# Multi-head attention schedule: probability-times-value matmuls split per head pair and emitted with a fixed lag behind the score matmuls

A Trainium2 kernel in raw Bass, reviewed for correctness before it was run.

## The reference

~~~python
import numpy as np
import jax
import jax.numpy as jnp
def _softmax(x, axis=-1):
    return jax.nn.softmax(x, axis=axis)
def _gelu(x):
    return jax.nn.gelu(x, approximate=True)
def _silu(x):
    return jax.nn.silu(x)
def _sigmoid(x):
    return jax.nn.sigmoid(x)
def _layernorm(x, axis=-1, eps=1e-05):
    m = jnp.mean(x, axis=axis, keepdims=True)
    v = jnp.var(x, axis=axis, keepdims=True)
    return (x - m) / jnp.sqrt(v + eps)
def _scatter_add(tgt, idx, src, axis=0):
    return tgt.at[idx].add(src)
def _segment_sum(src, seg, n):
    return jax.ops.segment_sum(src, seg, n)
kernel_name = 'mk_macaron_d1_jaxref_r8_ae5a44'
def setup_inputs(seed: int=0):
    np.random.seed(seed)
    _w = jnp.asarray
    def _L0_attn_setup():
        import jax, jax.numpy as jnp
        import numpy as np
        B, T, D = (2, 256, 128)
        H = 16
        HD = D // H
        DL = 64
        NR = 64
        EPS = 1.1920929e-07
        def _rms_norm(x, w):
            ms = jnp.mean(jnp.square(x), axis=-1, keepdims=True)
            return x * jax.lax.rsqrt(ms + EPS) * w
        key = jax.random.key(seed)
        ks = jax.random.split(key, 10)
        s = 0.02
        return {'x': jax.random.normal(ks[0], (B, T, D), dtype=jnp.float32), 'W_DQ': jax.random.normal(ks[1], (DL, HD), dtype=jnp.float32) * s, 'W_UQ': jax.random.normal(ks[2], (HD, DL), dtype=jnp.float32) * s, 'W_DKV': jax.random.normal(ks[3], (2 * DL, HD), dtype=jnp.float32) * s, 'W_UKV': jax.random.normal(ks[4], (2 * HD, 2 * DL), dtype=jnp.float32) * s, 'W_QR': jax.random.normal(ks[5], (NR, HD), dtype=jnp.float32) * s, 'W_KR': jax.random.normal(ks[6], (NR, HD), dtype=jnp.float32) * s, 'W_O': jax.random.normal(ks[7], (HD, HD), dtype=jnp.float32) * s, 'q_norm_w': jnp.ones((HD,), dtype=jnp.float32), 'k_norm_w': jnp.ones((HD,), dtype=jnp.float32)}
    _L0_attn_in = _L0_attn_setup()
    def _L0_ffn_setup():
        import jax, jax.numpy as jnp
        import numpy as np
        DIM = 128
        DEPTH = 2
        HEADS = 8
        DIM_HEAD = 64
        WINDOW = 64
        INNER = HEADS * DIM_HEAD
        HID = int(DIM * 4 * 2 / 3)
        B, N = (2, 1024)
        QK_SCALE = 8.0
        def shift_token(t):
            t1, t2 = jnp.split(t, 2, axis=-1)
            t2 = jnp.pad(t2, ((0, 0), (1, 0), (0, 0)))[:, :-1]
            return jnp.concatenate([t1, t2], axis=-1)
        def l2norm(t):
            return t / jnp.clip(jnp.linalg.norm(t, axis=-1, keepdims=True), 1e-12)
        def rotate_half(x):
            x1, x2 = jnp.split(x, 2, axis=-1)
            return jnp.concatenate([-x2, x1], axis=-1)
        def rotary_xpos(q, k):
            n = q.shape[-2]
            half_idx = jnp.arange(0, DIM_HEAD, 2, dtype=jnp.float32)
            inv_freq = 1.0 / 10000.0 ** (half_idx / DIM_HEAD)
            t = jnp.arange(n, dtype=jnp.float32)
            freqs = t[:, None] * inv_freq[None, :]
            freqs = jnp.concatenate([freqs, freqs], axis=-1)
            base = (half_idx + 0.4 * DIM_HEAD) / (1.4 * DIM_HEAD)
            power = (t - n // 2) / float(WINDOW // 2)
            scale = base[None, :] ** power[:, None]
            scale = jnp.concatenate([scale, scale], axis=-1)
            cos, sin = (jnp.cos(freqs), jnp.sin(freqs))
            q = q * cos * scale + rotate_half(q) * sin * scale
            k = k * cos / scale + rotate_half(k) * sin / scale
            return (q, k)
        def local_attention(q, k, v):
            b, h, n, d = q.shape
            w = n // WINDOW
            bq = q.reshape(b, h, w, WINDOW, d) * QK_SCALE
            bk = k.reshape(b, h, w, WINDOW, d)
            bv = v.reshape(b, h, w, WINDOW, d)
            def look_around(t):
                p = jnp.pad(t, ((0, 0), (0, 0), (1, 0), (0, 0), (0, 0)))
                return jnp.concatenate([p[:, :, :w], p[:, :, 1:]], axis=3)
            bk, bv = (look_around(bk), look_around(bv))
            bt = jnp.arange(n).reshape(w, WINDOW)
            btp = jnp.pad(bt, ((1, 0), (0, 0)), constant_values=-1)
            btk = jnp.concatenate([btp[:w], btp[1:]], axis=1)
            sim = jnp.einsum('bhwid,bhwjd->bhwij', bq, bk)
            i = bt[:, :, None]
            j = btk[:, None, :]
            mask = (i < j) | (i > j + WINDOW) | (j == -1)
            sim = jnp.where(mask, -jnp.finfo(sim.dtype).max, sim)
            attn = jax.nn.softmax(sim, axis=-1)
            out = jnp.einsum('bhwij,bhwjd->bhwid', attn, bv)
            return out.reshape(b, h, n, d)
        def _layer(x, wqkv, qs, ksc, wo, lg, lb, w1, b1, w2, b2):
            b, n, _ = x.shape
            h = shift_token(x)
            qkv = h @ wqkv
            q, k, v = jnp.split(qkv, 3, axis=-1)
            to_heads = lambda t: t.reshape(b, n, HEADS, DIM_HEAD).transpose(0, 2, 1, 3)
            q, k, v = (to_heads(q), to_heads(k), to_heads(v))
            q = l2norm(q) * qs
            k = l2norm(k) * ksc
            q, k = rotary_xpos(q, k)
            o = local_attention(q, k, v)
            o = o.transpose(0, 2, 1, 3).reshape(b, n, INNER)
            x = x + o @ wo
            h = shift_token(x)
            mu = h.mean(-1, keepdims=True)
            var = h.var(-1, keepdims=True)
            h = (h - mu) / jnp.sqrt(var + 1e-05) * lg + lb
            h = h @ w1 + b1
            a, g = jnp.split(h, 2, axis=-1)
            h = a * jax.nn.gelu(g, approximate=False)
            x = x + h @ w2 + b2
            return x
        key = jax.random.key(seed)
        ks = jax.random.split(key, 6)
        return {'x': jax.random.normal(ks[0], (B, N, DIM), jnp.float32), 'wqkv': jax.random.normal(ks[1], (DEPTH, DIM, 3 * INNER), jnp.float32) * 0.02, 'q_scale': jnp.ones((DEPTH, DIM_HEAD), jnp.float32), 'k_scale': jnp.ones((DEPTH, DIM_HEAD), jnp.float32), 'wo': jax.random.normal(ks[2], (DEPTH, INNER, DIM), jnp.float32) * 0.02, 'ln_g': jnp.ones((DEPTH, DIM), jnp.float32), 'ln_b': jnp.zeros((DEPTH, DIM), jnp.float32), 'w1': jax.random.normal(ks[3], (DEPTH, DIM, 2 * HID), jnp.float32) * 0.02, 'b1': jnp.zeros((DEPTH, 2 * HID), jnp.float32), 'w2': jax.random.normal(ks[4], (DEPTH, HID, DIM), jnp.float32) * 0.02, 'b2': jnp.zeros((DEPTH, DIM), jnp.float32)}
    _L0_ffn_in = _L0_ffn_setup()
    _d = {'L0_attn_x': _L0_attn_in['x'], 'L0_attn_W_DQ': _L0_attn_in['W_DQ'], 'L0_attn_W_UQ': _L0_attn_in['W_UQ'], 'L0_attn_W_DKV': _L0_attn_in['W_DKV'], 'L0_attn_W_UKV': _L0_attn_in['W_UKV'], 'L0_attn_W_QR': _L0_attn_in['W_QR'], 'L0_attn_W_KR': _L0_attn_in['W_KR'], 'L0_attn_W_O': _L0_attn_in['W_O'], 'L0_attn_q_norm_w': _L0_attn_in['q_norm_w'], 'L0_attn_k_norm_w': _L0_attn_in['k_norm_w'], 'L0_ffn_wqkv': _L0_ffn_in['wqkv'], 'L0_ffn_q_scale': _L0_ffn_in['q_scale'], 'L0_ffn_k_scale': _L0_ffn_in['k_scale'], 'L0_ffn_wo': _L0_ffn_in['wo'], 'L0_ffn_ln_g': _L0_ffn_in['ln_g'], 'L0_ffn_ln_b': _L0_ffn_in['ln_b'], 'L0_ffn_w1': _L0_ffn_in['w1'], 'L0_ffn_b1': _L0_ffn_in['b1'], 'L0_ffn_w2': _L0_ffn_in['w2'], 'L0_ffn_b2': _L0_ffn_in['b2']}
    _x0 = _d['L0_attn_x']
    _d['L0_attn_x'] = jax.random.normal(jax.random.fold_in(jax.random.key(seed), 1), (1, 2048, 128), dtype=_x0.dtype)
    del _x0
    return _d
def reference(L0_attn_x, L0_attn_W_DQ, L0_attn_W_UQ, L0_attn_W_DKV, L0_attn_W_UKV, L0_attn_W_QR, L0_attn_W_KR, L0_attn_W_O, L0_attn_q_norm_w, L0_attn_k_norm_w, L0_ffn_wqkv, L0_ffn_q_scale, L0_ffn_k_scale, L0_ffn_wo, L0_ffn_ln_g, L0_ffn_ln_b, L0_ffn_w1, L0_ffn_b1, L0_ffn_w2, L0_ffn_b2):
    def _L0_attn_ref(x, W_DQ, W_UQ, W_DKV, W_UKV, W_QR, W_KR, W_O, q_norm_w, k_norm_w):
        import jax, jax.numpy as jnp
        import numpy as np
        B, T, D = (2, 256, 128)
        H = 16
        HD = D // H
        DL = 64
        NR = 64
        EPS = 1.1920929e-07
        def _rms_norm(x, w):
            ms = jnp.mean(jnp.square(x), axis=-1, keepdims=True)
            return x * jax.lax.rsqrt(ms + EPS) * w
        b, t, d = x.shape
        scale = HD ** (-0.5)
        xh = x.reshape(b, t, H, HD).transpose(0, 2, 1, 3)
        c_q = jnp.einsum('bhtd,ld->bhtl', xh, W_DQ)
        q_c = jnp.einsum('bhtl,dl->bhtd', c_q, W_UQ)
        q_c_norm = _rms_norm(q_c, q_norm_w)
        q_r = jnp.einsum('bhtd,rd->bhtr', q_c_norm, W_QR)
        q = jnp.concatenate([q_c_norm, q_r], axis=-1)
        c_kv = jnp.einsum('bhtd,ld->bhtl', xh, W_DKV)
        kv = jnp.einsum('bhtl,dl->bhtd', c_kv, W_UKV)
        k_c, v_c = (kv[..., :HD], kv[..., HD:])
        k_c_norm = _rms_norm(k_c, k_norm_w)
        k_r = jnp.einsum('bhtd,rd->bhtr', xh, W_KR)
        k = jnp.concatenate([k_c_norm, k_r], axis=-1)
        scores = jnp.einsum('bhqd,bhkd->bhqk', q, k) * scale
        causal = jnp.triu(jnp.full((t, t), -jnp.inf, dtype=scores.dtype), k=1)
        attn = jax.nn.softmax(scores + causal, axis=-1)
        ctx = jnp.einsum('bhqk,bhkd->bhqd', attn, v_c)
        out = jnp.einsum('bhtd,od->bhto', ctx, W_O)
        return out.transpose(0, 2, 1, 3).reshape(b, t, d)
    def _L0_ffn_ref(x, wqkv, q_scale, k_scale, wo, ln_g, ln_b, w1, b1, w2, b2):
        import jax, jax.numpy as jnp
        import numpy as np
        DIM = 128
        DEPTH = 2
        HEADS = 8
        DIM_HEAD = 64
        WINDOW = 64
        INNER = HEADS * DIM_HEAD
        HID = int(DIM * 4 * 2 / 3)
        B, N = (2, 1024)
        QK_SCALE = 8.0
        def shift_token(t):
            t1, t2 = jnp.split(t, 2, axis=-1)
            t2 = jnp.pad(t2, ((0, 0), (1, 0), (0, 0)))[:, :-1]
            return jnp.concatenate([t1, t2], axis=-1)
        def l2norm(t):
            return t / jnp.clip(jnp.linalg.norm(t, axis=-1, keepdims=True), 1e-12)
        def rotate_half(x):
            x1, x2 = jnp.split(x, 2, axis=-1)
            return jnp.concatenate([-x2, x1], axis=-1)
        def rotary_xpos(q, k):
            n = q.shape[-2]
            half_idx = jnp.arange(0, DIM_HEAD, 2, dtype=jnp.float32)
            inv_freq = 1.0 / 10000.0 ** (half_idx / DIM_HEAD)
            t = jnp.arange(n, dtype=jnp.float32)
            freqs = t[:, None] * inv_freq[None, :]
            freqs = jnp.concatenate([freqs, freqs], axis=-1)
            base = (half_idx + 0.4 * DIM_HEAD) / (1.4 * DIM_HEAD)
            power = (t - n // 2) / float(WINDOW // 2)
            scale = base[None, :] ** power[:, None]
            scale = jnp.concatenate([scale, scale], axis=-1)
            cos, sin = (jnp.cos(freqs), jnp.sin(freqs))
            q = q * cos * scale + rotate_half(q) * sin * scale
            k = k * cos / scale + rotate_half(k) * sin / scale
            return (q, k)
        def local_attention(q, k, v):
            b, h, n, d = q.shape
            w = n // WINDOW
            bq = q.reshape(b, h, w, WINDOW, d) * QK_SCALE
            bk = k.reshape(b, h, w, WINDOW, d)
            bv = v.reshape(b, h, w, WINDOW, d)
            def look_around(t):
                p = jnp.pad(t, ((0, 0), (0, 0), (1, 0), (0, 0), (0, 0)))
                return jnp.concatenate([p[:, :, :w], p[:, :, 1:]], axis=3)
            bk, bv = (look_around(bk), look_around(bv))
            bt = jnp.arange(n).reshape(w, WINDOW)
            btp = jnp.pad(bt, ((1, 0), (0, 0)), constant_values=-1)
            btk = jnp.concatenate([btp[:w], btp[1:]], axis=1)
            sim = jnp.einsum('bhwid,bhwjd->bhwij', bq, bk)
            i = bt[:, :, None]
            j = btk[:, None, :]
            mask = (i < j) | (i > j + WINDOW) | (j == -1)
            sim = jnp.where(mask, -jnp.finfo(sim.dtype).max, sim)
            attn = jax.nn.softmax(sim, axis=-1)
            out = jnp.einsum('bhwij,bhwjd->bhwid', attn, bv)
            return out.reshape(b, h, n, d)
        def _layer(x, wqkv, qs, ksc, wo, lg, lb, w1, b1, w2, b2):
            b, n, _ = x.shape
            h = shift_token(x)
            qkv = h @ wqkv
            q, k, v = jnp.split(qkv, 3, axis=-1)
            to_heads = lambda t: t.reshape(b, n, HEADS, DIM_HEAD).transpose(0, 2, 1, 3)
            q, k, v = (to_heads(q), to_heads(k), to_heads(v))
            q = l2norm(q) * qs
            k = l2norm(k) * ksc
            q, k = rotary_xpos(q, k)
            o = local_attention(q, k, v)
            o = o.transpose(0, 2, 1, 3).reshape(b, n, INNER)
            x = x + o @ wo
            h = shift_token(x)
            mu = h.mean(-1, keepdims=True)
            var = h.var(-1, keepdims=True)
            h = (h - mu) / jnp.sqrt(var + 1e-05) * lg + lb
            h = h @ w1 + b1
            a, g = jnp.split(h, 2, axis=-1)
            h = a * jax.nn.gelu(g, approximate=False)
            x = x + h @ w2 + b2
            return x
        for l in range(DEPTH):
            x = _layer(x, wqkv[l], q_scale[l], k_scale[l], wo[l], ln_g[l], ln_b[l], w1[l], b1[l], w2[l], b2[l])
        return x
    x = L0_attn_x
    x = x + 0.5 * _L0_ffn_ref(_layernorm(x, axis=-1), L0_ffn_wqkv, L0_ffn_q_scale, L0_ffn_k_scale, L0_ffn_wo, L0_ffn_ln_g, L0_ffn_ln_b, L0_ffn_w1, L0_ffn_b1, L0_ffn_w2, L0_ffn_b2)
    x = x + _L0_attn_ref(_layernorm(x, axis=-1), L0_attn_W_DQ, L0_attn_W_UQ, L0_attn_W_DKV, L0_attn_W_UKV, L0_attn_W_QR, L0_attn_W_KR, L0_attn_W_O, L0_attn_q_norm_w, L0_attn_k_norm_w)
    x = x + 0.5 * _L0_ffn_ref(_layernorm(x, axis=-1), L0_ffn_wqkv, L0_ffn_q_scale, L0_ffn_k_scale, L0_ffn_wo, L0_ffn_ln_g, L0_ffn_ln_b, L0_ffn_w1, L0_ffn_b1, L0_ffn_w2, L0_ffn_b2)
    return x
_drawn_inputs = setup_inputs
def setup_inputs(seed=0):
    import zlib
    import numpy as np
    out = dict(_drawn_inputs(seed))
    spreads = {'L0_attn_q_norm_w': (1.0, 0.6),
     'L0_attn_k_norm_w': (1.0, 0.6),
     'L0_ffn_q_scale': (1.0, 0.6),
     'L0_ffn_k_scale': (1.0, 0.6),
     'L0_ffn_ln_g': (1.0, 0.6),
     'L0_ffn_ln_b': (0.0, 0.8),
     'L0_ffn_b1': (0.0, 0.8),
     'L0_ffn_b2': (0.0, 0.1)}
    factors = {'L0_attn_W_DQ': 8.0,
     'L0_attn_W_UQ': 26.204,
     'L0_attn_W_DKV': 8.0,
     'L0_attn_W_UKV': 8.0,
     'L0_attn_W_QR': 25.323,
     'L0_attn_W_KR': 8.0,
     'L0_attn_W_O': 8.0,
     'L0_ffn_wqkv': 3.463,
     'L0_ffn_wo': 3.438,
     'L0_ffn_w1': 5.293,
     'L0_ffn_w2': 5.209}
    for name, (base, spread) in spreads.items():
        noise = np.random.default_rng([zlib.crc32(name.encode()), seed]).standard_normal(out[name].shape)
        drawn = base * np.exp(spread * noise) if base else spread * noise
        out[name] = jnp.asarray(drawn.astype(out[name].dtype))
    for name, factor in factors.items():
        out[name] = (out[name] * factor).astype(out[name].dtype)
    return out
~~~

## The kernel before

This version passed the check below.

Parts that the change does not touch are left out, as marked.

~~~python
import numpy as np
from contextlib import ExitStack
import concourse.bass as bass
from concourse import mybir
def macaron_kernel(nc: bass.Bass, I: dict, out: bass.AP):
    f32 = mybir.dt.float32
    bf16 = mybir.dt.bfloat16
    ALU = mybir.AluOpType
    ACT = mybir.ActivationFunctionType
    AX = mybir.AxisListType
    P = 128
    NTOK, DIM = I["L0_attn_x"].shape[1:]
    T = NTOK // P
    DEPTH = I["L0_ffn_wqkv"].shape[0]
    HEADS, DH, WIN = 8, 64, 64
    INNER = HEADS * DH
    PAIRS = HEADS // 2
    HID = I["L0_ffn_w2"].shape[1]
    HC = -(-HID // P)
    HT_ = HC * P
    G = 4
    NG = T // G
    MH, HD = 16, 8
    MG = MH // 4
    VW = 16
    LN_EPS = 1e-5
    RMS_EPS = 1.1920929e-07
    MSCALE = HD ** -0.5
    with ExitStack() as ctx:
        def sb(name, shape, dt=f32):
            return ctx.enter_context(nc.sbuf_tensor(name, shape, dt))
        def sem(name):
            return ctx.enter_context(nc.semaphore(name))
# ... lines 34 to 68 left out
        s_b_score = sem("b_score")
        s_b_pv = sem("b_pv")
        s_c_T = sem("c_T")
        s_ln_rstd = sem("ln_rstd")
# ... lines 73 to 113 left out
        s_m_mrow = sem("m_mrow")
        s_b_exp = sem("b_exp")
        s_c_ev = sem("c_ev")
        s_c_zero = sem("c_zero")
# ... lines 118 to 153 left out
        banks = ctx.enter_context(nc.psum_tensor("banks", [P, 8, 512], f32))
        psum = [banks[:, i, :] for i in range(8)]
        psA = [0, 1]
        BM, BC = 2, 3
        psB = [4, 6]
        ARENA = 38400
        arena = sb("arena", [P, ARENA])
        at = [0]
        def view(shape, dt=f32):
            n = int(np.prod(shape[1:])) * (4 if dt == f32 else 2) // 4
            v = arena[:, at[0]:at[0] + n]
            at[0] += n
            assert at[0] <= ARENA
            if dt != f32:
                v = v.bitcast(dt)
            names = "abcdef"[:len(shape) - 1]
            if len(shape) > 2:
                v = v.rearrange(f"p ({' '.join(names)}) -> p {' '.join(names)}", **{c: s for c, s in zip(names, shape[1:])})
            return v
# ... lines 173 to 175 left out
        hT = view([P, 2, P + 1])
        sqb = view([P, 2 * INNER])
        ss = view([P, 2, 16])
        rn = view([P, 2, 16])
        ra = view([P, 2 * INNER])
        rb = view([P, 2 * INNER])
        qk = view([P, 2 * INNER])
        va = view([P, 2, INNER])
        vm = view([P, 2, INNER])
        qbd = view([P, PAIRS, 2, P])
        kring = view([P, PAIRS, 2, 2, WIN])
        nm = view([P, 2, PAIRS])
        sm = view([P, 2, PAIRS])
        rs = view([P, 2, PAIRS])
        prob = view([P, 2, PAIRS, P])
        pT = view([P, 2, PAIRS, P])
        oT = view([P, 2, PAIRS, P])
        hb = view([P, 2, G, DIM])
        xb2 = view([P, 2, G, DIM])
        hn = view([P, 2, G, DIM])
        hnT = view([P, 2, G * P])
        gl = view([P, HC, G * P])
        hid = view([P, HC, G * P])
        fst = view([P, 2, G, 6])
        fmv = view([P, 2, G, 2])
        fve = view([P, 2, G])
        frs = view([P, 2, G])
        ffn_words = at[0]
        spare = xa[1][:, 1:, :].rearrange("p t d -> p (t d)")
        bdw = spare[:, 0:8 * P].rearrange("p (n c) -> p n c", n=8)
        bdu = spare[:, 8 * P:9 * P]
        bdm = spare[:, 14 * P:15 * P]
        mask_in = spare[:, 9 * P:14 * P].rearrange("p (n c) -> p n c", n=5)
        yT = spare[:, 0:2 * G * P].rearrange("p (n c) -> p n c", n=2)
        mst = spare.bitcast(bf16).rearrange("p (n t c r) -> p n t c r", n=4, t=G, c=2)
        at[0] = 0
        kz = view([P, MH, NTOK], bf16)
        qst = view([P, MH // 2, NTOK], bf16)
        vv = view([P, T, MH, VW])
        shared = at[0]
        SW = MH * HD
        wqk = view([P, 2, SW])
        msq = view([P, G, 2 * SW])
        mss = view([P, G * 2 * MH])
        msd = view([P, G * 2 * MH])
        mrn = view([P, G * 2 * MH])
        mnt = view([P, G * 2 * MH])
        nb = view([P, 2, G, SW])
        stk = view([P, 2, G, MH, 8, HD], bf16)
        at[0] = shared
        mpart = view([P, MH, T, 4])
        nmx = view([P, 2, 2, G, 2])
        mr1 = view([P, 2, G, 2])
        pb = view([P, 4, 2, 512])
        cT = view([P, 512])
        rden = view([P, G, 4])
        cO = view([P, G * 4 * HD])
        tick = sb("tick", [P, 1])
        block = ctx.enter_context(nc.Block())
        NL = 2 * DEPTH
        QS = ((0, 1, 5), (2, 3), (6,))
        KS = ((3, 5, 6), (1, 2), (0,))
        MS = 4
        NQ = NTOK // 512
        CH_TABLES = NQ * MG // 2
        CH = [(g, q) for g in range(MG) for q in (range(NQ) if g % 2 == 0 else reversed(range(NQ)))]
        A_PER_S, M_LAG, C_LAG = 2, 6, 3
        sched, a_units, s_units, v_units = [], [], [], []
        a_list = []
        for n, (g, q) in enumerate(CH):
            for k in range(4 * q, 4 * q + 4):
                for h in range(4):
                    for c in range(q + 1):
                        a_list.append(("A", len(a_units)))
                        a_units.append((n, k, h, c))
            a_list.append(("P", n))
        b_lists = []
        for n, (g, q) in enumerate(CH):
            b = []
            for j in range(4 * q + 4):
                for hp in range(2):
                    b.append(("S", len(s_units)))
                    s_units.append((n, j, hp))
                if j:
                    b.append(("V", len(v_units)))
                    v_units.append((n, j - 1))
            b.append(("V", len(v_units)))
            v_units.append((n, 4 * q + 3))
            b_lists.append(b)
        due = []
        def emit(ev):
            sched.append(ev)
            for d in due:
                d[0] -= 1
            while due and due[0][0] <= 0:
                sched.append(due.pop(0)[1])
            if ev[0] == "P":
                due.append([M_LAG, ("M", ev[1])])
        for n, b in enumerate(b_lists):
            while ("M", n) not in sched:
                if a_list:
                    emit(a_list.pop(0))
                else:
                    due.sort(key=lambda d: d[0])
                    sched.append(due.pop(0)[1])
            for ev in b:
                emit(ev)
                if ev[0] == "S":
                    for _ in range(A_PER_S):
                        if a_list:
                            emit(a_list.pop(0))
            due.append([C_LAG, ("C", n)])
        sched += [d[1] for d in due]
        v_last = {n: i for i, (n, j) in enumerate(v_units)}
        @block.sync
        def _(sp):
            x_v, out_v = (d.rearrange("b (t p) d -> p (b t) d", p=P) for d in (I["L0_attn_x"], out))
            for h in range(2):
                sp.dma_start(xm[:, h * T // 2:(h + 1) * T // 2, :], x_v[:, h * T // 2:(h + 1) * T // 2, :]).then_inc(s_x_in, 16)
            sp.dma_start(ident[:], I["c_ident"]).then_inc(s_const_in, 16)
            sp.dma_start(wqkv[:, 0], I["L0_ffn_wqkv"][0]).then_inc(s_const_in, 16)
            sp.dma_start(mask_in, I["c_masks"]).then_inc(s_const_in, 16)
            sp.dma_start(bdw[:], I["m_factors"].rearrange("n k c -> k n c")).then_inc(s_const_in, 16)
            sp.dma_start(bdm, I["c_bdmask"]).then_inc(s_const_in, 16)
            sp.dma_start(qks[:, :, 0, :], I["L0_ffn_q_scale"].partition_broadcast(P)).then_inc(s_const_in, 16)
            sp.dma_start(qks[:, :, 1, :], I["L0_ffn_k_scale"].partition_broadcast(P)).then_inc(s_const_in, 16)
            sp.dma_start(rot[:], I["c_rot"]).then_inc(s_rot_in, 16)
            for l in range(DEPTH):
                if l:
                    sp.dma_start(wqkv[:, l], I["L0_ffn_wqkv"][l]).then_inc(s_weights_in, 16)
                sp.dma_start(wo[:, l], I["L0_ffn_wo"][l].rearrange("(c k) n -> k c n", k=P)).then_inc(s_weights_in, 16)
            sp.dma_start(shift[:], I["c_shift"]).then_inc(s_weights_in, 16)
            sp.dma_start(b2[:], I["L0_ffn_b2"].partition_broadcast(P)).then_inc(s_weights_in, 16)
            w_tail = HID - (HC - 1) * P
            sp.wait_ge(s_w_zero, 3)
            for a in range(2):
                sp.dma_start(w1[:, :, a * HT_:a * HT_ + HID], I["L0_ffn_w1"][:, :, a * HID:(a + 1) * HID].rearrange("l k n -> k l n")).then_inc(s_weights_in, 16)
            for l in range(DEPTH):
                sp.dma_start(w2[:, l, 0:HC - 1, :], I["L0_ffn_w2"][l, 0:(HC - 1) * P, :].rearrange("(c k) n -> k c n", k=P)).then_inc(s_weights_in, 16)
            sp.dma_start(w2[0:w_tail, :, HC - 1, :], I["L0_ffn_w2"][:, (HC - 1) * P:HID, :].rearrange("l k n -> k l n")).then_inc(s_weights_in, 16)
            with nc.allow_non_contiguous_dma(reason="bias and scale vectors, a few hundred words"):
                for a in range(2):
                    for l in range(DEPTH):
                        sp.dma_start(b1[:, l, a * HC:a * HC + HC - 1],
                                     I["L0_ffn_b1"][l, a * HID:a * HID + (HC - 1) * P].rearrange("(c k) -> k c", k=P)).then_inc(s_weights_in, 16)
                        sp.dma_start(b1[0:w_tail, l, a * HC + HC - 1:a * HC + HC],
                                     I["L0_ffn_b1"][l, a * HID + (HC - 1) * P:(a + 1) * HID].rearrange("(k o) -> k o", o=1)).then_inc(s_weights_in, 16)
                sp.dma_start(lg[:], I["L0_ffn_ln_g"].rearrange("l k -> k l")).then_inc(s_weights_in, 16)
                sp.dma_start(lb[:], I["L0_ffn_ln_b"].rearrange("l k -> k l")).then_inc(s_weights_in, 16)
            sp.wait_ge(s_c_T, CH_TABLES)
            sp.dma_start(rot[:], I["c_rot"]).then_inc(s_rot_in, 16)
            for g in range(NG):
                sp.wait_ge(s_fin, g + 1)
                sp.dma_start(out_v[:, G * g:G * (g + 1), :], xm[:, G * g:G * (g + 1), :]).then_inc(s_stored, 16)
            sp.wait_ge(s_stored, 16 * NG)
        NCONST = 16 * 7
        NWEIGHT = 16 * (2 * DEPTH - 1 + 2 + 2 + DEPTH + 1 + 4 * DEPTH + 2)
        @block.gpsimd
        def _(pool):
            nc.gpsimd.memset(nhalf[:], -0.5).then_inc(s_init, 1)
            nc.gpsimd.memset(xa[0][:, 0, :], 0.0).then_inc(s_init, 1)
            nc.gpsimd.memset(xa[1][:, 0, :], 0.0).then_inc(s_init, 1)
            pool.wait_ge(s_init, 3)
            def att_zero():
                nc.gpsimd.memset(qbd[:], 0.0).then_inc(s_att_zero, 1)
                nc.gpsimd.memset(vm[:, 0, :], 0.0).then_inc(s_att_zero, 1)
            def ln_rstd(i, g):
                pool.wait_ge(s_ln_var, i + 1)
                ts = slice(G * g, G * (g + 1))
                nc.gpsimd.tensor_tensor(rstd[:, ts], mv[:, ts, 1], nhalf[:, 0:G], ALU.pow).then_inc(s_ln_rstd, 1)
            def copy_x(L, t):
                N = T * L + t
                if L % DEPTH == 0:
                    pool.wait_ge(s_ln_done, t // G + 1 if L == 0 else 3 * NG)
                else:
                    pool.wait_ge(s_ff_out, NG * L if t // G == NG - 1 else NG * (L - 1) + t // G + 1)
                if N > 1:
                    pool.wait_ge(s_x_T, N - 1)
                nc.gpsimd.tensor_copy(xs[:, t % 2], xa[L % 2][:, t + 1, :]).then_inc(s_x_copy, 1)
            def no_keys(L):
# ... lines 356 to 367 left out
            def layer(L):
# ... lines 369 to 374 left out
                for i in range(T + 2):
                    K = T * L + i
                    if i < T:
# ... lines 378 to 385 left out
                        if i + 2 < T:
                            copy_x(L, i + 2)
                    else:
                        h_left(L, i - T)
                        h_rstd(L, i - T)
# ... lines 391 to 432 left out
            for i in range(NG):
                ln_rstd(2 * NG + i, CH[NQ * (MG - 1) + i][1])
            pool.wait_ge(s_mla_done, 1)
            for L in range(DEPTH, NL):
                layer(L)
        @block.scalar
        def _(act):
# ... lines 440 to 455 left out
            def attend(L, k):
# ... lines 457 to 504 left out
                if 0 <= i + 1 < T:
                    n = i + 1
                    N = T * L + n
# ... lines 508 to 511 left out
                    if n > 0:
                        act.wait_ge(s_h_T, N)
                        sc.copy(hT[64:128, n % 2, 0:1], hT[64:128, (n - 1) % 2, P:P + 1])
                    else:
                        sc.copy(hT[64:128, 0, 0:1], xa[L % 2][64:128, 0, 0:1])
                    sc.copy(hT[64:128, n % 2, 1:P + 1], psum[6][64:128, 0:P]).then_inc(s_h_T, 1)
# ... lines 518 to 526 left out
            def layer(L):
                for k in range(-1 if L % DEPTH else -3, T):
                    attend(L, k)
                ahead = (L + 1) % DEPTH
# ... lines 531 to 545 left out
                    attend(L + 1, -2)
            def bd_maps():
                act.wait_ge(s_bd_u, 1)
                sc.copy(bdu, psum[6][:, 0:P]).then_inc(s_bd_uev, 1)
            act.wait_ge(s_all_in, 1)
            bd_maps()
            for L in range(DEPTH):
                layer(L)
            act.wait_ge(s_mla_free, 1)
            def y_ev(g):
                act.wait_ge(s_m_yT, g + 1)
                if g > 1:
                    act.wait_ge(s_m_proj, g - 1)
                sc.copy(yT[:, g % 2], psum[0]).then_inc(s_m_yTev, 1)
            def project_ev(g):
                act.wait_ge(s_m_proj, g + 1)
                if g > 0:
                    act.wait_ge(s_m_ms, g)
                sc.activation(msq[:], banks[:, 4:8, 0:2 * SW], ACT.Square).then_inc(s_m_sq, 1)
                sc.copy(vv[:, G * g:G * (g + 1), :, 0:HD], banks[:, 4:8, 3 * SW:].rearrange("p t (h d) -> p t h d", h=MH)).then_inc(s_m_vev, 1)
                act.wait_ge(s_m_ms, g + 1)
                if g > 0:
                    act.wait_ge(s_m_rms, g)
                sc.activation(msd[:], mss[:], ACT.Sqrt).then_inc(s_m_sd, 1)
            def stack_copies(g):
                q, k = (stk[:, a].rearrange("p t h s d -> p (t h) s d") for a in range(2))
                if g == 0:
                    act.wait_ge(s_stk_zero, 2)
                act.wait_ge(s_m_part, 3 * g + 1)
                sc.copy(q[:, :, 0:2, :], q[:, :, 5:6, :].to_broadcast([P, G * MH, 2, HD]))
                sc.copy(k[:, :, 3:7:3, :], k[:, :, 5:6, :].to_broadcast([P, G * MH, 2, HD]))
                act.wait_ge(s_m_part, 3 * g + 2)
                sc.copy(q[:, :, 3, :], q[:, :, 2, :])
                sc.copy(k[:, :, 1, :], k[:, :, 2, :])
                act.wait_ge(s_m_part, 3 * g + 3)
                sc.copy(q[:, :, 6, :], nb[:, 0].rearrange("p t (h d) -> p (t h) d", h=MH))
                sc.copy(k[:, :, 0, :], nb[:, 1].rearrange("p t (h d) -> p (t h) d", h=MH)).then_inc(s_m_stk, 1)
            def q_stack_ev(g):
                for t in range(G):
                    k = G * g + t
                    act.wait_ge(s_m_QT, k + 1)
                    sc.copy(qst[:, :, k * P:(k + 1) * P], psum[1].bitcast(bf16).rearrange("p (c t) -> p c t", c=MH // 2)).then_inc(s_m_qst, 1)
            y_ev(0)
            project_ev(0)
            y_ev(1)
            for g in range(NG):
                stack_copies(g)
                if g + 1 < NG:
                    project_ev(g + 1)
                if g + 2 < NG:
                    y_ev(g + 2)
                q_stack_ev(g)
            for ev, n in sched:
                if ev == "M":
                    g, q = CH[n]
                    act.wait_ge(s_m_mT, n + 1)
                    src = psum[BM].bitcast(bf16).rearrange("p (t c q) -> p c t q", t=G, c=2)
                    for r in (8 * MS, 64 + 8 * MS):
                        last = sc.copy(qst[r:r + HD, 2 * g:2 * g + 2, 512 * q:512 * (q + 1)].rearrange("p c (t q) -> p c t q", t=G),
                                       src[r:r + HD])
                    last.then_inc(s_m_mrow, 1)
                elif ev == "S":
                    ch, j, hp = s_units[n]
                    w = 512 - max(0, P * (j - 4 * CH[ch][1]))
                    act.wait_ge(s_b_score, n + 1)
                    if n > 3:
                        act.wait_ge(s_b_pv, n // 2 - 1)
                    sc.activation(pb[:, n % 4, :, 0:w], banks[:, psB[n % 2]:psB[n % 2] + 2, 0:w], ACT.Exp).then_inc(s_b_exp, 1)
                elif ev == "C":
                    act.wait_ge(s_b_pv, v_last[n] + 1)
                    if n > 0:
                        act.wait_ge(s_c_T, n)
                    sc.copy(cT[:], psum[BC]).then_inc(s_c_ev, 1)
            for L in range(DEPTH, NL):
                layer(L)
        @block.vector
        def _(dve):
            ve = nc.vector
            own = [0]
            def link(ins):
                own[0] += 1
                ins.then_inc(s_dve_link, 1)
                dve.wait_ge(s_dve_link, own[0])
            def ln_stats(i, g):
                if i >= NG:
                    dve.wait_ge(s_ln_done, i - NG + 1)
                for t in range(G * g, G * (g + 1)):
                    last = ve.bn_stats(stat[:, t, :], xm[:, t, :])
                link(last)
                for t in range(G * g, G * (g + 1)):
                    last = ve.bn_aggr(mv[:, t, :], stat[:, t, :])
                link(last)
                ts = slice(G * g, G * (g + 1))
                ve.tensor_scalar(mv[:, ts, 1], mv[:, ts, 1], LN_EPS, None, ALU.add).then_inc(s_ln_var, 1)
            def ln_apply(i, g):
                dve.wait_ge(s_ln_rstd, i + 1)
                for t in range(G * g, G * (g + 1)):
                    last = ve.tensor_scalar(xa[0][:, t + 1, :], xm[:, t, :], mv[:, t, 0:1], rstd[:, t:t + 1], ALU.subtract, ALU.mult)
                last.then_inc(s_ln_done, 1)
            def tables(L, tiles):
                sc_ = qks[:, L % DEPTH]
                for t in tiles:
                    ve.tensor_tensor(rts[:, t, 0], rot[:, t, 0], sc_, ALU.mult)
                    ve.tensor_tensor(rts[:, t, 1, :, 0:32], rot[:, t, 1, :, 0:32], sc_[:, :, 32:64], ALU.mult)
                    last = ve.tensor_tensor(rts[:, t, 1, :, 32:64], rot[:, t, 1, :, 32:64], sc_[:, :, 0:32], ALU.mult)
                link(last)
            def rope(L, i, a):
                src = psum[a].rearrange("p (h d) -> p h d", h=HEADS)
                o1 = ra[:, a * INNER:(a + 1) * INNER].rearrange("p (h d) -> p h d", h=HEADS)
                o2 = rb[:, a * INNER:(a + 1) * INNER].rearrange("p (h d) -> p h d", h=HEADS)
                tc, ts = (rts[:, i, f, a, :].unsqueeze(1).to_broadcast([P, HEADS, DH]) for f in range(2))
                ve.tensor_tensor(o1, src, tc, ALU.mult)
                ve.tensor_tensor(o2[:, :, 0:32], src[:, :, 32:64], ts[:, :, 0:32], ALU.mult)
                return ve.tensor_tensor(o2[:, :, 32:64], src[:, :, 0:32], ts[:, :, 32:64], ALU.mult)
            def scaled(L, t, a):
                Kt = T * L + t
                dve.wait_ge(s_qk_rnorm, Kt + 1)
                dve.wait_ge(s_rope_sum, 2 * Kt + a + 1)
                if Kt > 0:
                    dve.wait_ge(s_k_T if a else s_q_T, Kt)
                half = slice(a * INNER, (a + 1) * INNER)
                ve.tensor_tensor(qk[:, half].rearrange("p (h d) -> p h d", h=HEADS), ra[:, half].rearrange("p (h d) -> p h d", h=HEADS),
                                 rn[:, t % 2, 8 * a:8 * a + 8].unsqueeze(2).to_broadcast([P, HEADS, DH]), ALU.mult).then_inc(s_qk_scaled, 1)
            def normalised(L, t, w):
                dve.wait_ge(s_p_exp, 2 * (T * L + t) + w + 1)
                link(ve.reciprocal(rs[:, w, :], sm[:, w, :]))
                ve.tensor_tensor(prob[:, w], prob[:, w], rs[:, w, :].unsqueeze(2).to_broadcast([P, PAIRS, P]), ALU.mult).then_inc(s_p_norm, 1)
            def attend(L, k):
                i = k + 2
                K, Ki = T * L + k, T * L + i
                if 0 <= k < T:
                    for w in range(2):
                        K2 = 2 * K + w
# ... lines 679 to 748 left out
            def part_end(L, g):
# ... lines 750 to 752 left out
                if L == DEPTH - 1:
                    link(last)
                    ln_stats(NG + g, g)
                else:
                    last.then_inc(s_fin, 1)
            def layer(L):
                if L == 0:
# ... lines 760 to 764 left out
                    tables(L, range(T // 2, T))
                for k in range(0 if L == 0 else -1 if L % DEPTH else -2, T + 1):
                    attend(L, k)
                ahead = (L + 1) % DEPTH
# ... lines 769 to 851 left out
            def parts(g):
                if g > 0:
                    dve.wait_ge(s_m_KT, G * g)
                else:
                    dve.wait_ge(s_stk_zero, 2)
                rest = nb[:].rearrange("p a t (h d) -> p (a t h) d", h=MH)
# ... lines 858 to 876 left out
            for g in range(NG):
# ... lines 878 to 884 left out
                if g + 1 < NG:
                    add_rotary(g + 1)
            for ev, n in sched:
                if ev == "A":
                    ch, k, h, c = a_units[n]
                    w = min(512, P * (k + 1) - 512 * c)
                    dve.wait_ge(s_a_score, n + 1)
                    ve.tensor_reduce(mpart[:, 4 * CH[ch][0] + h, k, c:c + 1], psum[psA[n % 2]][:, 0:w], AX.X, ALU.max).then_inc(s_a_max, 1)
                elif ev == "P":
                    g, q = CH[n]
                    dve.wait_ge(s_a_max, max(i for i, u in enumerate(a_units) if u[0] == n) + 1)
                    nx = nmx[:, n % 2]
                    link(ve.tensor_reduce(nx.rearrange("p a t c -> p c a t"), mpart[:, 4 * g:4 * g + 4, 4 * q:4 * q + 4, 0:q + 1].rearrange("p (c a) t n -> p c a t n", a=2),
# ... lines 898 to 907 left out
                    ve.tensor_copy(dst[:, :, :, :, 2], mr1[:]).then_inc(s_m_parts, 1)
                elif ev == "C":
                    hg, q = CH[n]
                    dve.wait_ge(s_c_T, n + 1)
                    src = psum[BM].rearrange("p (t h c) -> p t h c", t=G, h=4)
# ... lines 913 to 918 left out
                    if i >= 0:
                        dve.wait_ge(s_c_out, n + 1)
                        ln_stats(2 * NG + i, q)
                        if i > 0:
                            ln_apply(2 * NG + i - 1, CH[n - 1][1])
                        if i < NQ - 1:
                            dve.wait_ge(s_rot_in, 32)
                            tables(DEPTH, range(i * T // (NQ - 1), (i + 1) * T // (NQ - 1)))
            ve.memset(tick[:], 0.0).then_inc(s_mla_done, 1)
            ln_apply(3 * NG - 1, CH[-1][1])
            for L in range(DEPTH, NL):
                layer(L)
        @block.tensor
        def _(pe):
            te = nc.tensor
            def attend(L, k):
                i = k + 2
                K, Ki = T * L + k, T * L + i
                if 0 <= k < T:
# ... lines 938 to 942 left out
                    for w in range(2):
                        if w and i < T:
                            pe.wait_ge(s_h_T, Ki + 1)
                        mask = wmask[:, 1 if w else (2 if k == 0 else 0), :].unsqueeze(1).to_broadcast([P, PAIRS, P])
                        te.matmul(psum[5 + w], identb[:], mask, start=True, stop=False, skip_group_check=True)
                        for p in range(PAIRS):
                            flat = kring[:, p].rearrange("p h s q -> p (h s) q")
                            keys = flat[:, u:u + 3:2, :] if w else (flat[:, 0:4:3, :] if u == 0 else flat[:, 1:3, :])
                            last = te.matmul(psum[5 + w][:, p * P:(p + 1) * P], qbd[:, p, w, :], keys, start=False, stop=True, skip_group_check=True)
                        last.then_inc(s_score, 1)
# ... lines 953 to 1061 left out
            def layer(L):
                for k in range(-1 if L % DEPTH else -3, T + 1):
                    attend(L, k)
                ahead = (L + 1) % DEPTH
# ... lines 1066 to 1070 left out
                for g in range(NG):
                    pe.wait_ge(s_hn_Tev, NG * L + g + 1)
                    up(L, g, 0)
                    if g == 0:
                        pe.wait_ge(s_attn_add, T * (L + 1))
                    else:
                        down(L, g - 1)
                    if g + 1 < NG:
# ... lines 1079 to 1092 left out
            UQ, DQ, UK, DKV, QR, KR, UV, WO = range(8)
# ... lines 1094 to 1117 left out
            def stack_T(g):
                pe.wait_ge(s_m_stk, g + 1)
                for t in range(G):
                    k = G * g + t
                    for a in range(2):
                        if a == 0 and k > 0:
                            pe.wait_ge(s_m_qst, k)
                        if a == 1 and k > 1:
                            pe.wait_ge(s_m_kz, k - 1)
                        bank = psum[1 if a == 0 else 2 + t % 2].bitcast(bf16)
                        for c in range(MH // 2):
                            src = stk[:, a, t, 2 * c:2 * c + 2].rearrange("p h s d -> p (h s d)")
                            last = te.transpose(bank[:, c * P:(c + 1) * P], src, identb[:])
                        last.then_inc(s_m_KT if a else s_m_QT, 1)
            y_T(0)
            project(0)
            y_T(1)
            for g in range(NG):
                if g + 1 < NG:
                    project(g + 1)
                if g + 2 < NG:
                    y_T(g + 2)
                stack_T(g)
            pe.wait_ge(s_m_qst, T)
            pe.wait_ge(s_m_kz, T)
            n_m = n_c = 0
            for ev, n in sched:
                if ev == "A":
                    ch, k, h, c = a_units[n]
                    hd = 4 * CH[ch][0] + h
                    w = min(512, P * (k + 1) - 512 * c)
                    diag = c == k // 4
                    if n > 1:
                        pe.wait_ge(s_a_max, n - 1)
                    bank = psum[psA[n % 2]]
                    ins = te.matmul(bank[:, 0:w], qst[:, hd // 2, k * P:(k + 1) * P], kz[:, hd, 512 * c:512 * c + w],
                                    start=True, stop=not diag, skip_group_check=True)
                    if diag:
                        ins = te.matmul(bank[:, w - P:w], identb[:], cmask[:, 0, :], start=False, stop=True, skip_group_check=True)
                    ins.then_inc(s_a_score, 1)
                elif ev == "M":
                    pe.wait_ge(s_m_parts, n + 1)
                    if n_m > 0:
                        pe.wait_ge(s_m_mrow, n_m)
                    if n_c > 0:
                        pe.wait_ge(s_c_out, n_c)
                    for t in range(G):
                        for c in range(2):
                            last = te.transpose(psum[BM].bitcast(bf16)[:, (2 * t + c) * P:(2 * t + c + 1) * P],
                                                mst[:, n % 4, t, c, :], identb[:])
                    last.then_inc(s_m_mT, 1)
                    n_m += 1
                elif ev == "S":
                    ch, j, hp = s_units[n]
                    g, q = CH[ch]
                    lo = max(0, P * (j - 4 * q))
                    if j == 0:
                        pe.wait_ge(s_m_mrow, ch + 1)
                    if n > 1:
                        pe.wait_ge(s_b_exp, n - 1)
                    for h2 in range(2):
                        hd = 4 * g + 2 * hp + h2
                        bank = psum[psB[n % 2] + h2]
                        diag = j >= 4 * q
                        last = te.matmul(bank[:, 0:512 - lo], kz[:, hd, j * P:(j + 1) * P], qst[:, hd // 2, 512 * q + lo:512 * (q + 1)],
                                         start=True, stop=not diag, skip_group_check=True)
                        if diag:
                            last = te.matmul(bank[:, 0:P], identb[:], cmask[:, 1, :], start=False, stop=True, skip_group_check=True)
                    last.then_inc(s_b_score, 1)
                elif ev == "V":
                    ch, j = v_units[n]
                    g, q = CH[ch]
                    lo = max(0, P * (j - 4 * q))
                    pe.wait_ge(s_b_exp, 2 * n + 2)
                    if j == 0:
                        if ch > 0:
                            pe.wait_ge(s_c_ev, ch)
                        pe.wait_ge(s_c_zero, 1)
                        pe.wait_ge(s_v_one, 1)
                    for h in range(4):
                        last = te.matmul(psum[BC][32 * h:32 * h + VW, lo:512], vv[:, j, 4 * g + h, :],
                                         pb[:, (2 * n + h // 2) % 4, h % 2, 0:512 - lo],
                                         start=j == 0, stop=j == 4 * q + 3, skip_group_check=True)
                    last.then_inc(s_b_pv, 1)
                elif ev == "C":
                    pe.wait_ge(s_c_ev, n + 1)
                    if n_m > 0:
                        pe.wait_ge(s_m_mrow, n_m)
                    if n_c > 0:
                        pe.wait_ge(s_c_out, n_c)
                    for t in range(G):
                        last = te.transpose(psum[BM][:, t * P:(t + 1) * P], cT[:, t * P:(t + 1) * P], ident[:])
                    last.then_inc(s_c_T, 1)
                    n_c += 1
            pe.wait_ge(s_c_out, 16)
            for L in range(DEPTH, NL):
                layer(L)
_DATA = ['L0_attn_x', 'L0_ffn_wqkv', 'L0_ffn_q_scale', 'L0_ffn_k_scale', 'L0_ffn_wo', 'L0_ffn_ln_g', 'L0_ffn_ln_b',
         'L0_ffn_w1', 'L0_ffn_b1', 'L0_ffn_w2', 'L0_ffn_b2']
def constants(ntok):
    P, DH, WIN, HEADS = 128, 64, 64, 8
    T = ntok // P
    c = {"c_ident": np.eye(P, dtype=np.float32)}
    sh = np.zeros((P, 2, P), np.float32)
    sh[np.arange(P - 1), 0, np.arange(1, P)] = 1
    sh[P - 1, 1, 0] = 1
    c["c_shift"] = sh
    q = np.arange(P)[:, None] % WIN
    k = np.arange(P)[None, :]
    even = np.where(k < WIN, k <= q, k >= q + WIN)
    odd = (k >= q) & (k <= q + WIN)
    first = (k < WIN) & (k <= q)
    BIG = np.float32(-1e30)
    a = np.arange(P)
    by_query, by_key = a[None, :] <= a[:, None], a[:, None] <= a[None, :]
    c["c_masks"] = np.stack([np.where(m, np.float32(0), BIG) for m in (even, odd, first, by_query, by_key)], 1)
    c["c_bdmask"] = (a[:, None] // 8 == a[None, :] // 8).astype(np.float32)
    half = np.arange(0, DH, 2, dtype=np.float32)
    inv = (1.0 / np.float32(10000.0) ** (half / np.float32(DH))).astype(np.float32)
    t = np.arange(ntok, dtype=np.float32)
    fr = (t[:, None] * inv[None, :]).astype(np.float32)
    fr = np.concatenate([fr, fr], 1).astype(np.float64)
    base = ((half + np.float32(0.4 * DH)) / np.float32(1.4 * DH)).astype(np.float32)
    power = ((t - ntok // 2) / np.float32(WIN // 2)).astype(np.float32)
    sc = base[None, :].astype(np.float64) ** power[:, None].astype(np.float64)
    sc = np.concatenate([sc, sc], 1)
    cos, sin = np.cos(fr), np.sin(fr)
    sin[:, :DH // 2] *= -1
    rot = np.stack([np.stack([cos * sc * 8.0, cos / sc], 1), np.stack([sin * sc * 8.0, sin / sc], 1)], 1)
    c["c_rot"] = rot.reshape(T, P, 2, 2, DH).transpose(1, 0, 2, 3, 4).astype(np.float32)
    return c
def kernel(**inputs):
    import concourse.bacc as _bacc
    from concourse.bass_utils import run_bass_kernel_spmd as _run
    nc = _bacc.Bacc("TRN2", target_bir_lowering=False, num_devices=1)
    a = {n: np.ascontiguousarray(inputs[n]) for n in _DATA}
    a.update(constants(a["L0_attn_x"].shape[1]))
    g = {n: np.asarray(inputs["L0_attn_" + n]) for n in ("W_DQ", "W_UQ", "W_DKV", "W_UKV", "W_QR", "W_KR", "W_O", "q_norm_w", "k_norm_w")}
    def factor(w, heads):
        w = np.tile(w, (1, heads))
        out = np.zeros((128, 128), w.dtype)
        out[:w.shape[0], :w.shape[1]] = w
        return out
    a["m_factors"] = np.stack([factor(g["W_UQ"].T, 16), factor(g["W_DQ"], 16), factor(g["W_UKV"][:8].T, 16), factor(g["W_DKV"], 16),
                               factor(g["W_QR"], 16), factor(g["W_KR"], 16), factor(g["W_UKV"][8:], 1), factor(g["W_O"].T, 16)])
    a["m_qn"] = np.tile(g["q_norm_w"], 16)
    a["m_kn"] = np.tile(g["k_norm_w"], 16)
    arrays, I = {}, {}
    for name, v in a.items():
        v = np.ascontiguousarray(v)
        arrays[name] = v
        I[name] = nc.dram_tensor(name, v.shape, mybir.dt.from_np(v.dtype), kind="ExternalInput").ap()
    out = nc.dram_tensor("out", a["L0_attn_x"].shape, mybir.dt.float32, kind="ExternalOutput").ap()
# ... lines 1271 to 1274 left out
~~~

## The change

The change makes the probability-times-value step as fine-grained as the score step: one V unit now covers one head pair of one key tile, indexed by the same `s_units` list as S and exp. Each V is emitted `V_LAG` units behind its S, across chunk borders, so the tensor engine always has later score matmuls in hand while the scalar engine computes an exponential. The semaphore counts for `s_b_exp` and `s_b_pv` become one per unit. The chunk-ending C event is queued when the chunk's last V is emitted.

~~~diff
--- before.py
+++ after.py
@@ -238,31 +238,18 @@
         MS = 4
         NQ = NTOK // 512
         CH_TABLES = NQ * MG // 2
         CH = [(g, q) for g in range(MG) for q in (range(NQ) if g % 2 == 0 else reversed(range(NQ)))]
-        A_PER_S, M_LAG, C_LAG = 2, 6, 3
-        sched, a_units, s_units, v_units = [], [], [], []
+        A_PER_S, V_LAG, M_LAG, C_LAG = 2, 2, 6, 3
+        sched, a_units, s_units = [], [], []
         a_list = []
         for n, (g, q) in enumerate(CH):
             for k in range(4 * q, 4 * q + 4):
                 for h in range(4):
                     for c in range(q + 1):
                         a_list.append(("A", len(a_units)))
                         a_units.append((n, k, h, c))
             a_list.append(("P", n))
-        b_lists = []
-        for n, (g, q) in enumerate(CH):
-            b = []
-            for j in range(4 * q + 4):
-                for hp in range(2):
-                    b.append(("S", len(s_units)))
-                    s_units.append((n, j, hp))
-                if j:
-                    b.append(("V", len(v_units)))
-                    v_units.append((n, j - 1))
-            b.append(("V", len(v_units)))
-            v_units.append((n, 4 * q + 3))
-            b_lists.append(b)
         due = []
         def emit(ev):
             sched.append(ev)
             for d in due:
@@ -270,24 +257,32 @@
             while due and due[0][0] <= 0:
                 sched.append(due.pop(0)[1])
             if ev[0] == "P":
                 due.append([M_LAG, ("M", ev[1])])
-        for n, b in enumerate(b_lists):
+        v_next, v_last = 0, {}
+        for n, (g, q) in enumerate(CH):
             while ("M", n) not in sched:
                 if a_list:
                     emit(a_list.pop(0))
                 else:
                     due.sort(key=lambda d: d[0])
                     sched.append(due.pop(0)[1])
-            for ev in b:
-                emit(ev)
-                if ev[0] == "S":
+            for j in range(4 * q + 4):
+                for hp in range(2):
+                    emit(("S", len(s_units)))
+                    s_units.append((n, j, hp))
                     for _ in range(A_PER_S):
                         if a_list:
                             emit(a_list.pop(0))
-            due.append([C_LAG, ("C", n)])
+                    while v_next < len(s_units) - (0 if (n, j, hp) == (len(CH) - 1, 4 * q + 3, 1) else V_LAG):
+                        emit(("V", v_next))
+                        ch, jj, hh = s_units[v_next]
+                        if (jj, hh) == (4 * CH[ch][1] + 3, 1):
+                            v_last[ch] = v_next
+                            due.append([C_LAG, ("C", ch)])
+                        v_next += 1
+        due.sort(key=lambda d: d[0])
         sched += [d[1] for d in due]
-        v_last = {n: i for i, (n, j) in enumerate(v_units)}
         @block.sync
         def _(sp):
             x_v, out_v = (d.rearrange("b (t p) d -> p (b t) d", p=P) for d in (I["L0_attn_x"], out))
             for h in range(2):
@@ -608,9 +603,9 @@
                     ch, j, hp = s_units[n]
                     w = 512 - max(0, P * (j - 4 * CH[ch][1]))
                     act.wait_ge(s_b_score, n + 1)
                     if n > 3:
-                        act.wait_ge(s_b_pv, n // 2 - 1)
+                        act.wait_ge(s_b_pv, n - 3)
                     sc.activation(pb[:, n % 4, :, 0:w], banks[:, psB[n % 2]:psB[n % 2] + 2, 0:w], ACT.Exp).then_inc(s_b_exp, 1)
                 elif ev == "C":
                     act.wait_ge(s_b_pv, v_last[n] + 1)
                     if n > 0:
@@ -1184,20 +1179,20 @@
                         if diag:
                             last = te.matmul(bank[:, 0:P], identb[:], cmask[:, 1, :], start=False, stop=True, skip_group_check=True)
                     last.then_inc(s_b_score, 1)
                 elif ev == "V":
-                    ch, j = v_units[n]
+                    ch, j, hp = s_units[n]
                     g, q = CH[ch]
                     lo = max(0, P * (j - 4 * q))
-                    pe.wait_ge(s_b_exp, 2 * n + 2)
+                    pe.wait_ge(s_b_exp, n + 1)
                     if j == 0:
                         if ch > 0:
                             pe.wait_ge(s_c_ev, ch)
                         pe.wait_ge(s_c_zero, 1)
                         pe.wait_ge(s_v_one, 1)
-                    for h in range(4):
+                    for h in (2 * hp, 2 * hp + 1):
                         last = te.matmul(psum[BC][32 * h:32 * h + VW, lo:512], vv[:, j, 4 * g + h, :],
-                                         pb[:, (2 * n + h // 2) % 4, h % 2, 0:512 - lo],
+                                         pb[:, n % 4, h % 2, 0:512 - lo],
                                          start=j == 0, stop=j == 4 * q + 3, skip_group_check=True)
                     last.then_inc(s_b_pv, 1)
                 elif ev == "C":
                     pe.wait_ge(s_c_ev, n + 1)
~~~

## The check

The check is the build for the chip, then a run in the instruction-level simulator with its race detector on. The run must end, and the outputs must be finite and agree with the reference within bounds. The ways it can end:

A. it passes
B. a data race: two accesses to the same memory (SBUF, PSUM or DRAM) that nothing orders, a PSUM bank conflict among them
C. a semaphore race: a wait that different increments can meet, or an increment or clear that is not ordered with a wait and can change what the wait sees
D. deadlock or hang: instructions wait on each other for ever, whether the build finds the cycle, the simulator stops, or the run times out
E. NaN or inf turns up in an output or on the way
F. wrong values: finite, but they differ from the reference by more than the check allows
G. a read of memory that was never written or still holds another tile's data, or an access out of bounds
H. the build refuses the kernel: no space, an operand or instruction that the hardware rules do not allow, or a check of the builder such as low-precision accumulation
I. the chip stops the program with an error

## The review, before the run

PE, ACT and DVE walk the same `sched` list in order, and each handles only its own kinds of event. PE takes A, M, S, V and C. ACT takes M, S and C. DVE takes A, P and C. The risks are the new counts and the relative order of events in the list.

**Counts checked**
- Score banks: S n writes `psB[n % 2]` after `pe.wait_ge(s_b_exp, n - 1)`, so exp n-2 has finished reading. Safe.
- `pb` slots: exp n writes slot n % 4 after `act.wait_ge(s_b_pv, n - 3)`, so V n-4 is done. Safe.
- V n reads `pb[:, n % 4, h % 2, ...]` after `s_b_exp >= n + 1`. Heads `2 * hp, 2 * hp + 1` match the S unit. Safe.
- In `psum[BC]` each head has its own 32-partition quadrant, with `start=j == 0` per head. Splitting the four heads over two units does not let one head's start clear another's accumulation.
- `v_last[ch] + 1` equals the number of V increments through that chunk. The final flush uses lag 0 at (15, 3, 1), so all 320 V units are emitted.
- `M_LAG` and the BM bank waits are unchanged. No M entry sits ahead of a C entry in `due` at a chunk border for these sizes.

**Place of least trust: C(ch-1) against the first V of chunk ch**

V at j == 0 holds PE with `pe.wait_ge(s_c_ev, ch)`. ACT supplies that increment when it reaches C(ch-1). Let m be the last unit of chunk ch-1. V m is now emitted after S m+2, and only then is C queued with `C_LAG` = 3.

While A events remain, the next emits are S m+3, A, A. The count reaches 0 and C lands just before V m+1, which works. Without A events, the emits are S m+3 (2 left), V m+1 (1 left), S m+4 (0 left), then C. C now follows S m+4 in ACT's stream, while V m+1 precedes S m+4 in PE's stream.

**Does `a_list` run out?** NQ = 4 and MG = 4, so there are 16 chunks with q = 0,1,2,3,3,2,1,0 twice. There are 640 A plus 16 P, 656 items. The 320 S events each pop up to two.
- The loop `while ("M", n) not in sched` pops extra items before chunks 0, 1, 2, 3 and 11.
- Items popped before chunk 3 number 170, before chunk 11 498, before chunk 12 562, and before chunk 13 626.
- The remaining 30 go in the first 15 of chunk 13's 24 S events.
- Chunks 14 and 15 therefore start with the list empty.

**Chunk 14 with numbers.** Its first unit is 8 × 37 = 296, so m = 295.
- PE: S297, V295, S298, V296, S299. V296 is (14, 0, 0) and waits for `s_c_ev >= 14`.
- ACT: S298, S299, C13. S299 waits for `s_b_score >= 300`.
- `s_c_ev` stands at 13, because C13 has not run. PE cannot reach S299, so `s_b_score` stands at 299. ACT cannot pass S299 to reach C13.

Each engine waits for an increment that the other holds behind its own wait. The Trainium skill's page "Trainium Architecture — The Big Picture" says that engines have their own instruction streams and synchronise only through semaphores, so nothing else breaks the cycle. DVE then waits for `s_c_T` 14, and the rest of the kernel never starts.

The old order avoided this. With no A events it gave S, S, S, C, S, V at the border, so C always came before the next chunk's first V. With `C_LAG` = 2 the new order would also work: C would follow V296 and precede S299, and ACT has no V to wait in.

Chunks 1 to 13 have two A events at each border, so nothing fails before chunk 14. No unordered access or shared increment appeared on the way.

Chances: A 3%, B 2%, C 1%, D 91%, E 0.5%, F 1%, G 0.5%, H 0.5%, I 0.5%.

Forecast: D

## The result

The version deadlocked.

~~~text
DeadlockException: Deadlock detected!
simulate(): machine quiescent with 11 timeline(s) still parked — deadlock:
  core 0 I-17180: parked on SemWait { wait: SyncWait { sync_type: semaphore, id: 182, ant_name: Some("c_ev"), wait_mode: sem_ge_imm, wait_value: Some(14), wait_reg: None }, receive_overhead_ns: 12 }
  core 0 I-3491: parked on SemWait { wait: SyncWait { sync_type: semaphore, id: 135, ant_name: Some("b_score"), wait_mode: sem_ge_imm, wait_value: Some(300), wait_reg: None }, receive_overhead_ns: 4 }
  core 0 I-527: parked on SemWait { wait: SyncWait { sync_type: semaphore, id: 104, ant_name: Some("ln_var"), wait_mode: sem_ge_imm, wait_value: Some(10), wait_reg: None }, receive_overhead_ns: 35 }
  core 0 I-529: parked on DeviceAcquire { device: Engine { engine: Pool, component: WAIT_STAGE }, role: OTHER, parts: DeviceParts { mask: 65535, mode: 0 } }
  core 0 I-531: parked on DeviceAcquire { device: Engine { engine: Pool, component: WAIT_STAGE }, role: OTHER, parts: DeviceParts { mask: 65535, mode: 0 } }
  core 0 I-534: parked on DeviceAcquire { device: Engine { engine: Pool, component: WAIT_STAGE }, role: OTHER, parts: DeviceParts { mask: 65535, mode: 0 } }
  core 0 I-86: parked on SemWait { wait: SyncWait { sync_type: semaphore, id: 101, ant_name: Some("fin"), wait_mode: sem_ge_imm, wait_value: Some(1), wait_reg: None }, receive_overhead_ns: 0 }
  core 0 I-8794: parked on SemWait { wait: SyncWait { sync_type: semaphore, id: 137, ant_name: Some("c_T"), wait_mode: sem_ge_imm, wait_value: Some(14), wait_reg: None }, receive_overhead_ns: 7 }
  core 0 I-8796: parked on DeviceAcquire { device: Engine { engine: DVE, component: WAIT_STAGE }, role: OTHER, parts: DeviceParts { mask: 65535, mode: 0 } }
  core 0 I-8798: parked on DeviceAcquire { device: Engine { engine: DVE, component: WAIT_STAGE }, role: OTHER, parts: DeviceParts { mask: 65535, mode: 0 } }
  core 0 I-8800: parked on DeviceAcquire { device: Engine { engine: DVE, component: WAIT_STAGE }, role: OTHER, parts: DeviceParts { mask: 65535, mode: 0 } }
  Core 0: PE waits for ACT, ACT waits for PE.
  Core 0: PE is stuck at I-17180 (EventSemaphore, just before kernel.py:1193): c_ev (Sem182) is 13 and must be >= 14. ACT I-3495 (TensorCopy, kernel.py:613) would add 1, but comes 3 instructions after I-3491, where ACT is stuck; 2 more instructions would add to it.
[cut]
~~~

## The repair

A later version passed the same check. Against the failing version:

~~~diff
--- before.py
+++ after.py
@@ -272,18 +272,19 @@
                     s_units.append((n, j, hp))
                     for _ in range(A_PER_S):
                         if a_list:
                             emit(a_list.pop(0))
                     while v_next < len(s_units) - (0 if (n, j, hp) == (len(CH) - 1, 4 * q + 3, 1) else V_LAG):
                         emit(("V", v_next))
                         ch, jj, hh = s_units[v_next]
                         if (jj, hh) == (4 * CH[ch][1] + 3, 1):
                             v_last[ch] = v_next
+                            sched.append(("E", ch))
                             due.append([C_LAG, ("C", ch)])
                         v_next += 1
         due.sort(key=lambda d: d[0])
         sched += [d[1] for d in due]
         @block.sync
         def _(sp):
             x_v, out_v = (d.rearrange("b (t p) d -> p (b t) d", p=P) for d in (I["L0_attn_x"], out))
             for h in range(2):
                 sp.dma_start(xm[:, h * T // 2:(h + 1) * T // 2, :], x_v[:, h * T // 2:(h + 1) * T // 2, :]).then_inc(s_x_in, 16)
@@ -600,19 +601,19 @@
                                        src[r:r + HD])
                     last.then_inc(s_m_mrow, 1)
                 elif ev == "S":
                     ch, j, hp = s_units[n]
                     w = 512 - max(0, P * (j - 4 * CH[ch][1]))
                     act.wait_ge(s_b_score, n + 1)
                     if n > 3:
                         act.wait_ge(s_b_pv, n - 3)
                     sc.activation(pb[:, n % 4, :, 0:w], banks[:, psB[n % 2]:psB[n % 2] + 2, 0:w], ACT.Exp).then_inc(s_b_exp, 1)
-                elif ev == "C":
+                elif ev == "E":
                     act.wait_ge(s_b_pv, v_last[n] + 1)
                     if n > 0:
                         act.wait_ge(s_c_T, n)
                     sc.copy(cT[:], psum[BC]).then_inc(s_c_ev, 1)
             for L in range(DEPTH, NL):
                 layer(L)
         @block.vector
         def _(dve):
             ve = nc.vector
~~~

## Which parts matter

Each of these was run through the same check:

- only the part of the repair at lines 281 to 281 (from `due.append([C_LAG, ("C", ch)])`) of the failing version: deadlocked, as before
- only the part of the repair at lines 609 to 609 (from `elif ev == "C":`) of the failing version: deadlocked, as before

## Why

**The fault.** The scalar engine's evacuation of `psum[BC]` was tied to the event `("C", ch)`. That event is queued by `due.append([C_LAG, ("C", ch)])` and lands three emits after the chunk's last V. The new V loop lets the next chunk's first V come sooner than that. That V may not start before the evacuation: `pe.wait_ge(s_c_ev, ch)`.

**The order at chunk 14.** Units 0 to 295 belong to chunks 0 to 13: 240 in the first twelve, then 32 and 24. Except in the final flush, V n is emitted after S n+2. By the count in the review, `a_list` is empty before chunk 14. The list then reads S297, V295, with C13 queued at lag 3. After that come S298 (2 left), V296 (1 left), S299 (0 left), C13.

- PE, in code order: S298, then V296, then S299. V296 is the first unit of chunk 14 and waits for `c_ev` to reach 14. S299 would raise `b_score` to 300.
- ACT, in code order: the exponential of unit 298, then that of unit 299, then C13. Unit 299 waits for `b_score` to reach 300. C13's copy would raise `c_ev` to 14.

So PE waits at V296 for an increment that ACT holds behind unit 299. ACT waits at unit 299 for an increment that PE holds behind V296.

The tool prints both: `c_ev (Sem182) is 13 and must be >= 14`, and ACT parked on `b_score` with `wait_value: Some(300)`. The copy at `kernel.py:613` is `sc.copy(cT[:], psum[BC])`. The other parked timelines follow. DVE waits for `c_T` 14, GpSimd for `ln_var` 10, and the output DMA for `fin` 1.

Earlier borders survive because two A events follow each S there. S and two A's use up the lag, so C lands before the V. In the old version, without A's, the border ran S, S, S, C, S, V.

**The repair.** `sched.append(("E", ch))` puts a new event directly after the chunk's last V. `elif ev == "E":` moves ACT's evacuation to it. ACT's stream becomes exp 297, E13, exp 298, exp 299. Up to E13, the latest events that ACT needs from PE are S297, V295, M15 and C12, and all of these precede V296 on PE. The cycle is gone whatever the supply of A events.

The copy keeps its waits on `s_b_pv` and `s_c_T`, and the next chunk's V keeps its wait on `s_c_ev`. No ordering was dropped, so this is a cure. PE and DVE match no "E" and still act at C.

**Both lines are needed.** With only the first, nothing consumes E and ACT still acts at C. With only the second, no E exists, so by the code `c_ev` would never be incremented. Both runs deadlocked; their messages are not printed, so the reasons given here are read from the code.

The rest of the change (one `s_b_exp` and one `s_b_pv` count per unit, `pb[:, n % 4, ...]`, the two heads per V, the sort of `due`) stands unaltered in the passing version and is not at fault.

**Not settled.** `C_LAG` = 2 should also break this cycle, but it was not run. Chunk 15's border has no A events either and should stall the same way; the run never got there.

## On a chip

By the code it would hang on a chip too, since the two engines wait on each other's semaphores whatever the timing. The Trainium skill's page "Debugging Trainium Hangs" lists an unsatisfiable set of semaphore waits among the causes of kernel hangs, with `NRT_TIMEOUT` among the ways one shows; no chip run is shown.

## The review in hindsight

The review was right in letter, place and numbers. It named V296 waiting for `s_c_ev >= 14`, S299 waiting for `s_b_score >= 300`, and C13 behind S299 on ACT, and the tool prints those values.

The step that decided it was refusing to stop at the border with A events, where "C lands just before V m+1, which works". It asked "Does `a_list` run out?" and counted the 656 items against two per S. That put the empty list inside chunk 13 and left chunks 1 to 13 safe, which agrees with `c_ev` standing at 13.

Its remark that the new order would work with `C_LAG` = 2 was never run. The repair that was run separates the evacuation from the lagged event instead.

## What to carry to other kernels

When several engines replay one event list, write out each engine's own stream at every border and check that no wait precedes, in its stream, something the other engine needs before it can supply the increment. A lag counted in events changes meaning when filler events run out, so work the tail of the schedule with the filler list empty as well as the steady state. Consider placing an event that frees a buffer directly after the last use it depends on, with its semaphore waits kept, and repeat the stream check for the new place; only the work that may safely come later should carry the lag.
